# A change to a kernel

A Trainium2 kernel in raw Bass. Each change is traced through the code before it is run; then its result is given, and at the end why.

## The inputs

From the reference program:

~~~python
kernel_name = 'mk_gnn_preln_d2_gnn_r8_d3d61d'
~~~

The reference program's inputs, by name, type and shape:

~~~text
x: float32 [1250, 1024]
src: int32 [20000]
dst: int32 [20000]
edge_weight: float32 [20000]
L0_gnn_wenc: float32 [500, 1024]
L0_gnn_benc: float32 [500]
L0_gnn_wdec: float32 [1024, 500]
L0_gnn_bdec: float32 [1024]
L0_gnn_conv_weight: float32 [500, 500]
L0_gnn_lin_weight: float32 [500, 500]
L1_gnn_W: float32 [1024, 1024]
L1_gnn_b: float32 [1024]
~~~

## The kernel

This version passes the check below. Parts that the changes do not touch are left out, as marked.

~~~python
from contextlib import ExitStack
import concourse.bass as bass
from concourse import mybir
ALU = mybir.AluOpType
ACT = mybir.ActivationFunctionType
AX = mybir.AxisListType.X
F32 = mybir.dt.float32
F32R = mybir.dt.float32r
F16 = mybir.dt.float16
BF16 = mybir.dt.bfloat16
I32 = mybir.dt.int32
N = 1250
E = 20000
DIM = 1024
EMB = 500
PB = 125
NB = 10
FB = 4
KB = 8
NG = 5
GN = 250
# ... lines 22 to 29 left out
HW = NWIN // 2 + 1
# ... lines 31 to 38 left out
NXN = 6
# ... lines 40 to 44 left out
RA = R1 + 13120
A_SLOT = 10016
RC = RA + NG * A_SLOT
RH = RC + 25024
H_SLOT = 8000
RW = RH + NG * H_SLOT
# ... lines 51 to 53 left out
RX = RN + 4064
# ... lines 55 to 64 left out
class Signal:
    def __init__(self, sem, events, by=1):
# ... lines 67 to 69 left out
        self.values = {e: (i + 1) * by for i, e in enumerate(self.events)}
        self.n = 0
    def at(self, *event):
        return self.sem, self.values[event]
    def up(self, *event):
        assert self.events[self.n] == event, (self.events[self.n], event)
        self.n += 1
        return self.sem, self.by
# ... lines 78 to 81 left out
    def up(self):
        self.n += 1
        return self.sem, 1
    def now(self):
        return self.sem, self.n
def f32(ap):
    return ap.bitcast(F32)
def build(nc, x, src, dst, ew, dst_s, sd_rows, w_rows, wenc, benc, conv, lin, wdec, W, b, out):
# ... lines 90 to 92 left out
    def signal(name, events, by=1):
        return Signal(sem(name), events, by)
    def at(name, offset, shape, dt):
        return nc.alloc_sbuf_tensor_at(name, shape, dt, offset=SBUF0 + offset)
    small_at = [0]
    def small(name, shape, dt, width):
# ... lines 99 to 103 left out
        assert small_at[0] <= R1, small_at
# ... lines 105 to 117 left out
    col = {name: small(name, [128, NB], F32, 4) for name in
           ("ve", "sq", "ry", "rt", "rt2", "rstd", "nb", "sc2", "nb2", "degx", "deg", "dinv", "dsc", "dr",
            "va", "vx", "vb")}
    dq = small("dq", [128, NB, 3], F16, 2)
    edge_k = at("edge_k", R1, [128, 2, 2 * HW], BF16)
    edge_w = at("edge_w", R1 + 1024, [128, HW, 3, GB], BF16)
    iota_s = at("iota_s", R1 + 2560, [128, 128, GB], BF16)
    iota_m = iota_s[:, 0:KEYS, :]
    s_hot, m_hot = [], []
    for i, o in enumerate((R1 + 5088, RA + 4 * A_SLOT, RN + 4 * 4096)):
# ... lines 128 to 141 stand in the diff
    zlo = [at(f"zlo_{i}", RZ + i * Z_SLOT, [128, KB, GN], F32R) for i in range(2)]
    zhi = [at(f"zhi_{i}", RZ + i * Z_SLOT + 8000, [128, KB, GN], F32R) for i in range(2)]
    xn = [at(f"xn_{i}", RN + i * 4096 if i < 4 else RA + 3 * A_SLOT + (i - 4) * 4096, [128, DIM], F32) for i in range(NXN)]
    ra1 = RA + A_SLOT
    junk = at("junk", ra1, [128, 5, 500], BF16)
    wide = at("wide", RH + 4 * H_SLOT, [128, 2, DIM], BF16)
    d5 = at("d5", ra1 + 5024, [128, 500], I32)
    d16 = at("d16", ra1 + 7040, [128, 500], F16)
    o = ra1 + A_SLOT
# ... lines 151 to 153 left out
    assert 3072 + 6 * 1024 <= A_SLOT and 8192 <= A_SLOT
    o = RA
# ... lines 156 to 158 left out
    dinv_row = at("dinv_row", R1 + 8000, [128, N], F32)
    vjunk = at("vjunk", RX + 2 * A_SLOT, [128, N], BF16)
    assert RX + 2 * A_SLOT + 2500 <= REND
    cv32 = at("cv32", RN, [128, FB, EMB], F32)
    cvlo = at("cvlo", RN, [128, FB, EMB], F32R)
    cvhi = at("cvhi", RN + 8000, [128, FB, EMB], F32R)
    ln32 = at("ln32", RZ + Z_SLOT, [128, FB, EMB], F32)
    lnlo = at("lnlo", RZ + Z_SLOT, [128, FB, EMB], F32R)
    lnhi = at("lnhi", RZ + Z_SLOT + 8000, [128, FB, EMB], F32R)
# ... lines 168 to 178 stand in the diff
    bb = at("bb", RB, [128, DIM], F32)
    t32o = [RB + 4096, RB + 6144, R1 + 8192, R1 + 10240]
    t32 = [at(f"t32_{i}", t32o[i], [128, 512], F32) for i in range(4)]
    U_all = at("U_all", RH, [128, NG, KB, GN], F32)
    U_lo = at("U_lo", RH, [128, NG, KB, GN], F32R)
    U32, Ulo = ([a[:, u] for u in range(NG)] for a in (U_all, U_lo))
    RQ = RFREE + 3 * UNIT
# ... lines 186 to 196 left out
    Shi = [at(f"Shi_{i}", o, [128, 4, PB], F32R) for i, o in enumerate([RB + 2 * UNIT, RB + 3 * UNIT] + late[:4])]
    x1b = at("x1b", RG, [128, NB, DIM], F32)
    assert late[6] + UNIT <= RH and RB + 4 * UNIT <= REND
# ... lines 200 to 209 left out
    clt = [at(f"clt_{i}", o, [128, NB, PB], F16) for i, o in enumerate(
        (RFREE, RFREE + 2528, RH + 4 * H_SLOT, RH + 4 * H_SLOT + 2528))]
    assert RFREE + 2 * 2528 <= RC
    ps_all = ctx.enter_context(nc.psum_tensor("ps", [128, 8, 512], F32))
    ps = [ps_all[:, i, :] for i in range(8)]
    rows_d = nc.dram_tensor("rows_scratch", (2, N), F32).ap()
    dinv_d = nc.dram_tensor("dinv_scratch", (1, N), F32).ap()
    x1_d = nc.dram_tensor("x1_scratch", (NB, PB, DIM), F32).ap()
    c_d = nc.dram_tensor("c_scratch", (NT + 1, N), F16)
    clo_d = nc.dram_tensor("clo_scratch", (NB, PB, NB * PB), F16).ap()
    SLOTS = [("enc", g, f) for g in range(NG) for f in range(FB)] + [("conv", k) for k in range(NB)]
    NE = NG * FB
    SPLIT = 4 * GN // WD // BATCH
# ... lines 223 to 232 left out
    assert [i for h in hots for i in h] == list(range(NBATCH))
# ... lines 234 to 236 left out
        return range(i * BATCH, min(NWIN, (i + 1) * BATCH))
    WD_AT = ((0, 1), (2,), (3,), ())
    PAIRS = ((0, 1), (2, 3), (4,))
    SEQ = [("u", p, k) for p in range(len(PAIRS)) for k in range(KB)] + [("w", u, m) for u in range(NG) for m in ORDER]
    bank8 = {item: (2 + n) % 8 for n, item in enumerate(SEQ)}
    before8 = {item: SEQ[n - 8] if n >= 8 else None for n, item in enumerate(SEQ)}
    def turn_bank(k, h):
# ... lines 244 to 249 stand in the diff
        return [(i,) for i in range(n)]
    GF = [(g, f) for g in range(NG) for f in range(FB)]
    KC = [(k, c) for k in range(NB) for c in range(2)]
    d_d5 = signal("d_d5", [()], 16)
    d_xn = [signal(f"d_xn{i}", [(k,) for k in range(i, NB, NXN)], 16) for i in range(NXN)]
    d_we = [signal(f"d_we{f}", [()], 16) for f in range(FB)]
    d_be = signal("d_be", [()], 16)
# ... lines 257 to 260 left out
    d_drow = signal("d_drow", [()], 16)
    d_wd = signal("d_wd", [()], 16)
    d_c = signal("d_c", one(NB + 1), 16)
# ... lines 264 to 267 left out
    d_out = signal("d_out", [(u, half, c, i) for u in range(NG) for m, half, c in FINAL if (u, m) != (NG - 1, ORDER[-1])
# ... lines 269 to 279 left out
    norm_of = [n for n, (c0, c1) in enumerate(NORMS) for _ in range(c0, c1)]
# ... lines 281 to 291 left out
    enc_done = signal("enc_done", GF)
    hhi_ok = signal("hhi_ok", GF)
    hlo_ok = signal("hlo_ok", GF)
# ... lines 295 to 304 left out
    cvhi_ok = signal("cvhi_ok", one(2))
    cvlo_ok = signal("cvlo_ok", one(2))
    lnhi_ok = signal("lnhi_ok", [()])
    lnlo_ok = signal("lnlo_ok", [()])
    conv_done = signal("conv_done", one(NB))
    h2hi_ok = signal("h2hi_ok", one(NB))
    h2lo_ok = signal("h2lo_ok", one(NB))
# ... lines 312 to 322 stand in the diff
    sq_ok = signal("sq_ok", [()])
    dinv_ok = signal("dinv_ok", [()])
    va_ok = signal("va_ok", one(NB))
    wdhi_ok = signal("wdhi_ok", one(FB))
    wdlo_ok = signal("wdlo_ok", one(FB))
    dec_done = signal("dec_done", KC)
    x1_ok = signal("x1_ok", KC)
# ... lines 330 to 333 left out
    t32_ok = signal("t32_ok", KC)
# ... lines 335 to 342 left out
    W_SEQ = [e[1:] for e in SEQ if e[0] == "w"]
    S_ok = signal("S_ok", [(u, m) for u in range(NG) for m in (5, 2, 1, 6, 7)])
# ... lines 345 to 360 left out
    g_take = signal("g_take", [(k, what) for k in range(NB) for what in ("lo", "turn0", "turn1")])
# ... lines 362 to 365 left out
    clt_used = signal("clt_used", [("v", k) for k in range(NB)] + [("u", u) for u in range(NG)])
    vs, As, gs = Steps(sem("vector_step")), Steps(sem("scalar_step")), Steps(sem("general_step"))
    def sync(q):
# ... lines 369 to 393 left out
        with q.If(general > 0):
# ... lines 395 to 397 left out
            for i, (dest, s_ap) in enumerate(((ge_i[0:PB, 0, :], src), (ge_i[0:PB, 1, :], dst), (ge_w[0:PB, :], ew))):
# ... lines 399 to 404 left out
        q.dma_start(dinv_d[0].rearrange("(k p) -> p k", p=PB), col["dinv"][0:PB, :],
                    allow_slow_non_contiguous=True).then_inc(*d_dinv.up())
        q.wait_ge(*win_done.at(NWIN - 1))
        q.wait_ge(*settled.at())
        q.wait_ge(*d_dinv.at())
        q.dma_start(dinv_row[0:PB, :], dinv_d.to_broadcast([PB, N])).then_inc(*d_drow.up())
        for k in range(NB):
            q.wait_ge(*diagC.at(k))
            q.dma_start(c_d.ap()[k * PB:(k + 1) * PB, :], C[0:PB, k, :]).then_inc(*d_c.up(k))
# ... lines 414 to 420 stand in the diff
        q.wait_ge(*va_ok.at(NB - 1))
        q.wait_ge(*d_c.at(NB))
        for d in range(NB):
            q.dma_start(CT[:, d, :], bass.AP(tensor=c_d, offset=d * PB, ap=[[N, NT], [1, 128]]), transpose=True
                        ).then_inc(*d_ct.up(d))
        def load_clt(i, *event):
            q.dma_start(clt[i][0:PB].rearrange("p a c -> p (a c)"), clo_d[event[-1] * 2 + i % 2 if event[0] == "u" else event[-1]]
# ... lines 428 to 441 left out
        with q.If(general > 0):
            for u in range(NG):
# ... lines 444 to 450 left out
        for u in range(NG):
            for m, half, c in FINAL:
                k, cs = 2 * u + half, slice(512 * c, 512 * c + 512)
# ... lines 454 to 456 left out
                for i, (r0, r1) in enumerate(((0, 120), (120, PB))):
                    q.dma_start(out[k * PB + r0:k * PB + r1, cs], x1b[r0:r1, k, cs]).then_inc(*d_out.up(u, half, c, i))
        k = 2 * (NG - 1)
# ... lines 460 to 463 left out
        q.wait_ge(*d_out.at(NG - 1, 1, 0, 1))
# ... lines 465 to 467 left out
    def gpsimd(p):
# ... lines 469 to 474 left out
        for g in range(NG - 1):
            p.memset(f32(hhi[g][:, 0, :]), 1.0).then_inc(*one_row.up(g))
# ... lines 477 to 501 left out
        p.memset(f32(ouhi[0][:, 0, :]), 1.0).then_inc(*one_row0.up())
        p.wait_ge(*A_put.at(NU - 1))
        p.wait_ge(*made_v.at("loops"))
        for k in range(NB):
            d_ap = C[0:PB, k, k * PB:(k + 1) * PB]
            p.tensor_tensor(d_ap, d_ap, loops[0:PB, 0:PB], ALU.add).then_inc(*diagC.up(k))
        for k in range(NB - 1):
            for c in range(2):
                p.wait_ge(*t32_ok.at(k, c))
                cs = slice(512 * c, 512 * c + 512)
                p.tensor_tensor(glo[k][0:PB, cs], t32[(2 * k + c) % 4][0:PB, :], ghi[k][0:PB, cs], ALU.subtract
# ... lines 513 to 515 left out
        def row_sum(u, m):
            one_of, other, op = {5: ((0, 0), (0, 1), ALU.add), 2: ((1, 0), (1, 1), ALU.add), 1: ((0, 0), (1, 1), ALU.add),
                                 6: ((1, 0), (0, 0), ALU.subtract), 7: ((0, 1), (1, 1), ALU.subtract)}[m]
# ... lines 519 to 521 left out
        def row_lo(u, m):
            i = {3: 0, 4: 1}.get(m)
            of = S32[m][:, :, :] if i is None else quarter(u, i, i)
            o_ap = Slo[m][:, :, :] if i is None else Ulo[u][:, 4 * i:4 * i + 4, i * PB:i * PB + PB]
            p.wait_ge(*Shi_ok.at(u, m))
            p.tensor_tensor(o_ap, of, f32(Shi[W_SEQ.index((u, m)) % 6][:, :, :]), ALU.subtract).then_inc(*Slo_ok.up(u, m))
        p.wait_ge(*Blo_ok.at(3))
        p.wait_ge(*bias_ok.at(NB - 1))
        for u in range(NG):
# ... lines 531 to 547 left out
    def scalar(a):
# ... lines 549 to 558 left out
        def block_mean(k):
            a.wait_ge(*d_xn[k % NXN].at(k))
            a.activation(wide[0:PB, 0], xn[k % NXN][0:PB, :], ACT.Copy, scale=1.0 / DIM,
# ... lines 562 to 566 left out
        def wenc_hi(f):
            a.wait_ge(*d_we[f].at())
            a.activation(wehi[f][:, :, :], we32[f][:, :, :], ACT.Copy).then_inc(*whi_a.up(f))
        def z_relu(k, h):
            kw = dict(scale=col["rstd"][0:PB, k:k + 1], bias=col["nb"][0:PB, k:k + 1])
            part = xn[k % NXN][0:PB, 512 * h:512 * h + 512]
            a.wait_ge(*norm_ok.at(norm_of[k]))
            a.activation(part, part, ACT.Relu, **kw).then_inc(*relu_a.up(k, h))
# ... lines 575 to 582 left out
        def enc_sigmoid(s):
# ... lines 584 to 587 left out
            a.activation(h32[g][0:PB, f, :], ps[s % 3][0:PB, 0:GN], ACT.Sigmoid, bias=benc_t[0:PB, f:f + 1])
            if f == 0 and g < NG - 1:
                a.wait_ge(*one_row.at(g))
            a.activation(hhi[g][0:PB, f, :], ps[s % 3][0:PB, 0:GN], ACT.Sigmoid, bias=benc_t[0:PB, f:f + 1]
                         ).then_inc(*hhi_ok.up(g, f))
        def adj_evac(u):
            bank = 3 + u % 3
            v = ps[bank][0:PB, 0:500].rearrange("p (w x l a) -> p x a w l", w=WD, x=2, l=WD, a=NB)
            g, d0 = divmod(u * 25, GN)
            a.wait_ge(*win_done.at(u * WD + WD - 1))
            a.activation(C[0:PB, :, u * 25:u * 25 + 25].rearrange("p a (w l) -> p a w l", w=WD), v[:, 0], ACT.Copy)
            a.activation(A32[g][0:PB, :, d0:d0 + 25].rearrange("p a (w l) -> p a w l", w=WD), v[:, 1], ACT.Copy
                         ).then_inc(*A_put.up(u))
        def conv_evac_hi(k):
            a.wait_ge(*conv_done.at(k))
            a.activation(h2hi[0:PB, k, :], ps[(NE + k) % 3][0:PB, 0:EMB], ACT.Copy).then_inc(*h2hi_ok.up(k))
# ... lines 604 to 614 left out
        for s, slot in enumerate(SLOTS):
# ... lines 616 to 640 left out
            if s == 5:
                a.wait_ge(*key_turn.at(0))
                a.activation(edge_k[:, :, :].rearrange("p k (t w) -> p (k t) w", t=2),
                             ps[3][:, :].bitcast(BF16)[:, 0:512].rearrange("p (k w) -> p k w", w=128)[:, :, 0:HW], ACT.Copy
# ... lines 645 to 657 left out
            if s in (17, 18):
                js = slice(2 * s - 34, 2 * s - 32)
                a.wait_ge(*d_cv.at())
                a.activation(cvhi[:, js, :], cv32[:, js, :], ACT.Copy).then_inc(*cvhi_ok.up(s - 17))
            if s == 19:
                a.wait_ge(*d_lin.at())
                a.activation(lnhi[:, :, :], ln32[:, :, :], ACT.Copy).then_inc(*lnhi_ok.up())
            if slot[0] == "conv":
                conv_evac_hi(slot[1])
        def split_A(g, s0):
            if (g, s0) == (0, 0):
# ... lines 669 to 682 stand in the diff
                a.wait_ge(*deg_a.at(k - 2))
            a.activation(vjunk[0:PB, :], C[0:PB, k, :], ACT.Copy, accum_out=col["deg"][0:PB, k:k + 1]
# ... lines 685 to 704 stand in the diff
            a.wait_ge(*ve_ok.at(k))
            a.activation(col["sq"][0:PB, k:k + 1], col["ve"][0:PB, k:k + 1], ACT.Sqrt).then_inc(*sqk_ok.up(k))
        def norm2_apply(k):
            kw = dict(scale=col["sc2"][0:PB, k:k + 1], bias=col["nb2"][0:PB, k:k + 1])
            a.wait_ge(*nb2_ok.at(k))
            a.activation(ghi[k][0:PB, :], x1[0:PB, k, :], ACT.Relu, **kw).then_inc(*ghi_ok.up(k))
            for c in range(2):
# ... lines 712 to 720 left out
        def u_evac(p, k):
            us = PAIRS[p]
            a.wait_ge(*u_done.at(p, k))
            a.activation(U_all[:, us[0]:us[-1] + 1, k, :],
                         ps[bank8["u", p, k]][:, 0:len(us) * GN].rearrange("p (g n) -> p g n", n=GN), ACT.Copy
                         ).then_inc(*u_put.up(p, k))
        def W_hi(m):
# ... lines 728 to 734 left out
            a.activation(Bhi[m][:, :, :], B32[B_OF[m]][:, :, :], ACT.Copy).then_inc(*Bhi_ok.up(m))
        def row_hi(u, m):
# ... lines 737 to 746 left out
            a.activation(Shi[n % 6][:, :, :], of, ACT.Copy).then_inc(*Shi_ok.up(u, m))
# ... lines 748 to 763 left out
        for n, (u, m) in enumerate(W_SEQ):
            if n >= 4:
                row_hi(u, m)
        k = 2 * (NG - 1)
        for i in range(2):
            cs = slice(256 * i, 256 * i + 256)
            a.wait_ge(*half_ok.at(i))
            a.dma_start(out[k * PB + 120:(k + 1) * PB, cs], x1b[120:PB, k, cs]).then_inc(*d_side.up(i))
    def vector(v):
        v.memset(onesf[:, :], 1.0).then_inc(*made_v.up("ones"))
        v.memset(col["degx"][:, :], 0.0)
        v.memset(col["vx"][:, :], 0.0).then_inc(*vs.up())
        zeros = vs.now()
        v.wait_ge(*made_p.at("thr"))
        v.tensor_scalar(thr_half[:, :], thr[:, :], 0.5, None, ALU.subtract).then_inc(*made_v.up("thr_half"))
# ... lines 779 to 789 left out
        def find_windows(t):
            v.wait_ge(*counted.at(t))
            v.tensor_scalar(cnt[0:HW, t:t + 1], cnt[0:HW, t:t + 1], 0.5, NSAMP / 2 - 1.0, ALU.mult, ALU.add).then_inc(*vs.up())
            v.wait_ge(*vs.now())
            v.tensor_scalar(row_i[0:HW, t:t + 1], cnt[0:HW, t:t + 1], 0.0, None, ALU.max).then_inc(*row_ok.up(t))
        def with_eps(c0, c1, scale=1.0):
            return v.tensor_scalar(col["ve"][0:PB, c0:c1], mv[0:PB, c0:c1, 1], scale, EPS, ALU.mult, ALU.add)
        def norm_step(n):
            c0, c1 = NORMS[n]
            cs = slice(c0, c1)
            var, d = col["ve"][0:PB, cs], col["rstd"][0:PB, cs]
            y, t, t2 = (col[name][0:PB, cs] for name in ("ry", "rt", "rt2"))
# ... lines 802 to 805 left out
            elif c0 < 6:
                with_eps(c0, c0 + 1).then_inc(*vs.up())
                with_eps(c0 + 1, c1, 1.0 / DIM).then_inc(*vs.up())
            else:
                with_eps(c0, c1, 1.0 / DIM).then_inc(*vs.up())
            v.wait_ge(*vs.now())
            v.tensor_scalar(y.bitcast(I32), var.bitcast(I32), -0.5, float(0x5F3759DF), ALU.mult, ALU.add).then_inc(*vs.up())
            for new in (y, y, d):
                v.wait_ge(*vs.now())
                v.tensor_tensor(t, y, y, ALU.mult).then_inc(*vs.up())
                v.wait_ge(*vs.now())
                v.scalar_tensor_tensor(t2, t, -0.5, var, ALU.mult, ALU.mult).then_inc(*vs.up())
# ... lines 818 to 821 left out
            v.scalar_tensor_tensor(col["nb"][0:PB, cs], mv[0:PB, cs, 0], -1.0, d, ALU.mult, ALU.mult).then_inc(*norm_ok.up(n))
        def z_lo(k):
            g, i = divmod(k, 2)
            for h in range(2):
                o_ap = zlo[g % 2][:, 4 * h:4 * h + 4, i * PB:i * PB + PB]
# ... lines 827 to 830 left out
        def wenc_lo(f):
            v.wait_ge(*(whi_a if f else whi_p).at(f))
            v.tensor_tensor(welo[f][:, :, :], we32[f][:, :, :], f32(wehi[f][:, :, :]), ALU.subtract).then_inc(*wlo_ok.up(f))
# ... lines 834 to 863 left out
        def edge_keys():
            src_i = sdw[0:HW, :, 0, :]
            K = [k[0:HW] for k in kf]
            v.wait_ge(*d_gat[0].at())
            v.wait_ge(*d_gat[2].at())
            v.tensor_scalar(K[1], src_i, 1.0 / PB, -0.496, ALU.mult, ALU.add).then_inc(*vs.up())
# ... lines 870 to 872 left out
            v.tensor_scalar(K[3], K[1], MAGIC, None, ALU.add).then_inc(*vs.up())
# ... lines 874 to 877 left out
            v.tensor_scalar(K[1], K[3], MAGIC, None, ALU.subtract).then_inc(*vs.up())
            v.wait_ge(*vs.now())
            v.scalar_tensor_tensor(kb[0:HW, 0], K[1], -float(PB), K[0], ALU.mult, ALU.add).then_inc(*key_ok.up("s"))
            v.tensor_tensor(K[4], K[1], K[2], ALU.add).then_inc(*vs.up())
            v.wait_ge(*vs.now())
            v.tensor_copy(kb[0:HW, 1], K[4]).then_inc(*key_ok.up("key"))
            v.tensor_scalar(K[3], K[4], 0.0, None, ALU.is_ge).then_inc(*vs.up())
            v.wait_ge(*vs.now())
            v.scalar_tensor_tensor(K[5], K[4], float(KEYS), K[3], ALU.is_lt, ALU.mult).then_inc(*vs.up())
            v.wait_ge(*vs.now())
            v.tensor_reduce(got[0:HW, :], K[5].rearrange("p a e -> p (a e)"), AX, ALU.add).then_inc(*key_ok.up("got"))
        def edge_weights():
            K = [k[0:HW] for k in kf]
# ... lines 891 to 894 left out
            v.tensor_tensor(K[0], ww[0:HW], kb[0:HW, 2], ALU.subtract).then_inc(*vs.up())
            v.wait_ge(*vs.now())
            v.tensor_copy(kb[0:HW, 3], K[0]).then_inc(*vs.up())
            v.wait_ge(*vs.now())
            v.tensor_tensor(K[2], K[0], kb[0:HW, 3], ALU.subtract).then_inc(*vs.up())
            v.wait_ge(*vs.now())
            v.tensor_copy(kb[0:HW, 4], K[2]).then_inc(*key_ok.up("w"))
# ... lines 902 to 916 left out
        for s, slot in enumerate(SLOTS):
# ... lines 918 to 943 left out
            if s in (18, 19):
                js = slice(2 * s - 36, 2 * s - 34)
                v.wait_ge(*cvhi_ok.at(s - 18))
                v.tensor_tensor(cvlo[:, js, :], cv32[:, js, :], f32(cvhi[:, js, :]), ALU.subtract).then_inc(*cvlo_ok.up(s - 18))
# ... lines 948 to 951 left out
            if s == NE:
                v.wait_ge(*lnhi_ok.at())
                v.tensor_tensor(lnlo[:, :, :], ln32[:, :, :], f32(lnhi[:, :, :]), ALU.subtract).then_inc(*lnlo_ok.up())
# ... lines 955 to 961 left out
        with v.If(general > 0):
# ... lines 963 to 970 left out
            v.memset(loops[0:PB, :], 0.0).then_inc(*gs.up())
            v.wait_ge(*gs.now())
            v.tensor_copy(ge_f[0:PB, 0:2, :], ge_i[0:PB]).then_inc(*gs.up())
            for j in range(3):
                v.wait_ge(*gs.now())
                v.tensor_copy(ge_b[0:PB, :], ge_w[0:PB, :]).then_inc(*gs.up())
                v.wait_ge(*gs.now())
                v.tensor_copy(ge_f[0:PB, 2 + j, :], ge_b[0:PB, :]).then_inc(*gs.up())
                v.wait_ge(*gs.now())
                v.tensor_tensor(ge_w[0:PB, :], ge_w[0:PB, :], ge_f[0:PB, 2 + j, :], ALU.subtract).then_inc(*gs.up())
            v.wait_ge(*gs.now())
            lo = g_clo[0:PB].rearrange("p a c -> p (a c)")
            for k in range(NB):
                with v.Fori(0, CH) as i:
# ... lines 985 to 990 left out
                    for j in range(3):
                        ins = v.tensor_scalar(go_d[0:PB, 1 + j, :], gi_d[0:PB, :], d, ge_f[0:PB, 2 + j, bass.ds(i, 1)],
                                              ALU.is_equal, ALU.mult)
# ... lines 994 to 997 left out
                for g in range(NG):
                    bk, c0 = divmod(g * GN, 500)
                    v.tensor_copy(A32[g][0:PB, k, :], ps[3 + bk][0:PB, c0:c0 + GN])
                for bk, c0, c1 in BANKS:
                    v.tensor_copy(C[0:PB, k, c0:c1], ps[bk][0:PB, 0:c1 - c0]).then_inc(*gs.up())
                    v.wait_ge(*gs.now())
                    ins = v.tensor_tensor(lo[:, c0:c1], ps[bk][0:PB, 0:c1 - c0], C[0:PB, k, c0:c1], ALU.subtract)
                ins.then_inc(*g_take.up(k, "lo"))
                v.wait_ge(*g_take.at(k, "lo"))
                v.wait_ge(*zeros)
                v.tensor_reduce(col["degx"][0:PB, k:k + 1], lo, AX, ALU.add).then_inc(*gs.up())
# ... lines 1009 to 1015 left out
            v.wait_ge(*g_take.at(NB - 1, "turn1"))
            v.wait_ge(*gs.now())
            v.memset(got[:, :], 0.0).then_inc(*settled.up())
        h2lo_ok.n = h2lo_ok.values[NB - 2,] - 1
        settled.n = 0
        with v.Else():
            v.memset(got[:, :], 0.0).then_inc(*settled.up())
# ... lines 1023 to 1058 stand in the diff
                v.tensor_tensor(deg, col["deg"][0:PB, :], col["degx"][0:PB, :], ALU.add).then_inc(*dr_ok.up())
                v.wait_ge(*sq_ok.at())
                v.reciprocal(y, col["sq"][0:PB, :]).then_inc(*vs.up())
                v.wait_ge(*vs.now())
                v.tensor_tensor(t, y, y, ALU.mult).then_inc(*vs.up())
                v.wait_ge(*vs.now())
                v.tensor_tensor(t2, t, deg, ALU.mult).then_inc(*vs.up())
                v.wait_ge(*vs.now())
                v.tensor_scalar(t, t2, -0.5, 1.5, ALU.mult, ALU.add).then_inc(*vs.up())
                v.wait_ge(*vs.now())
                v.tensor_tensor(col["dinv"][0:PB, :], t, y, ALU.mult).then_inc(*dinv_ok.up())
                v.wait_ge(*dinv_ok.at())
                v.tensor_scalar(col["dsc"][0:PB, :], col["dinv"][0:PB, :], 1.0 / GSCALE, None, ALU.mult).then_inc(*vs.up())
        dsc_ready = vs.now()
        with v.If(general > 0):
            v.memset(ps[7][0:PB, 0:32], 0.0).then_inc(*gs.up())
            v.tensor_scalar(col["dr"][0:PB, :], col["dinv"][0:PB, :], GSCALE, None, ALU.mult).then_inc(*gs.up())
            for j in range(3):
                v.wait_ge(*gs.now())
                ins = v.tensor_copy(dq[0:PB, :, j], col["dr"][0:PB, :])
                if j < 2:
                    ins.then_inc(*gs.up())
                    v.wait_ge(*gs.now())
                    v.tensor_tensor(col["dr"][0:PB, :], col["dr"][0:PB, :], dq[0:PB, :, j], ALU.subtract).then_inc(*gs.up())
# ... lines 1083 to 1085 left out
            v.tensor_reduce(col["dr"][0:PB, :], ps[7][0:PB, 0:30].rearrange("p (k j) -> p k j", j=3), AX, ALU.add
                            ).then_inc(*gs.up())
            v.wait_ge(*gs.now())
            v.tensor_scalar(col["vx"][0:PB, :], col["dr"][0:PB, :], 1.0 / GSCALE, None, ALU.mult).then_inc(*gs.up())
            v.wait_ge(*gs.now())
        v.wait_ge(*va_ok.at(NB - 1))
        v.tensor_tensor(col["vx"][0:PB, :], col["va"][0:PB, :], col["vx"][0:PB, :], ALU.add).then_inc(*vs.up())
        v.wait_ge(*vs.now())
        v.tensor_tensor(col["vb"][0:PB, :], col["vx"][0:PB, :], col["dinv"][0:PB, :], ALU.mult).then_inc(*vs.up())
        vb_ready = vs.now()
        def residual(k, c):
# ... lines 1097 to 1099 left out
            v.tensor_tensor(r, r, ps[dec_bank(k, c)][0:PB, 0:512], ALU.add).then_inc(*x1_ok.up(k, c))
        def norm2_stats(k, c):
            v.wait_ge(*x1_ok.at(k, c))
            return v.bn_stats(stats[0:PB, k, c, :], x1[0:PB, k, 512 * c:512 * c + 512])
        def norm2_step(k, n):
            ks = slice(k, k + 1)
            y, t, t2, var, r, s2 = (col[name][0:PB, ks] for name in ("ry", "rt", "rt2", "ve", "rstd", "sc2"))
            if n == 0:
                v.wait_ge(*sqk_ok.at(k))
                v.reciprocal(y, col["sq"][0:PB, ks]).then_inc(*vs.up())
            else:
                v.wait_ge(*step_done[0])
            if n == 1:
                v.tensor_tensor(t, y, y, ALU.mult).then_inc(*vs.up())
            if n == 2:
                v.tensor_tensor(t2, t, var, ALU.mult).then_inc(*vs.up())
            if n == 3:
                v.tensor_scalar(t, t2, -0.5, 1.5, ALU.mult, ALU.add).then_inc(*vs.up())
            if n == 4:
                v.tensor_tensor(r, t, y, ALU.mult).then_inc(*vs.up())
            if n == 5:
                v.tensor_scalar(s2, r, col["dinv"][0:PB, ks], GSCALE, ALU.mult, ALU.mult).then_inc(*vs.up())
            if n == 6:
                v.scalar_tensor_tensor(col["nb2"][0:PB, ks], mv[0:PB, k, 0:1], -1.0, s2, ALU.mult, ALU.mult
# ... lines 1124 to 1148 left out
        for c in range(2):
            cs = slice(512 * c, 512 * c + 512)
            v.wait_ge(*t32_ok.at(k, c))
            v.tensor_tensor(glo[k][0:PB, cs], t32[(2 * k + c) % 4][0:PB, :], ghi[k][0:PB, cs], ALU.subtract
# ... lines 1153 to 1156 left out
        for k in range(NB):
            v.wait_ge(*(glo_p.at(k, 1) if k < NB - 1 else glo_v.at(k, 1)))
            v.scalar_tensor_tensor(x1[0:PB, k, :], bb[0:PB, :], col["vb"][0:PB, k:k + 1], x1[0:PB, k, :], ALU.mult, ALU.add
                                   ).then_inc(*bias_ok.up(k))
        v.tensor_scalar(col["dr"][0:PB, :], col["dsc"][0:PB, :], -1.0, None, ALU.mult).then_inc(*vs.up())
# ... lines 1162 to 1164 left out
        def W_lo(m):
            v.wait_ge(*Bhi_ok.at(m))
            v.tensor_tensor(Blo[m][:, :, :], B32[B_OF[m]][:, :, :], f32(Bhi[m][:, :, :]), ALU.subtract
# ... lines 1168 to 1170 left out
        W_sum(1, "S1", "B11", "B22", ALU.add)
# ... lines 1172 to 1198 left out
        for i, done in enumerate((half_done.at(), w_done.at(*LAST))):
            r = x1b[0:PB, k, 256 * i:256 * i + 256]
            v.wait_ge(*done)
            v.scalar_tensor_tensor(r, ps[(bank8[("w", *LAST)] + i) % 8][0:PB, 256 * i:256 * i + 256], col["dsc"][0:PB, k:k + 1], r,
                                   ALU.mult, ALU.add).then_inc(*half_ok.up(i))
    def tensor(t):
        def mm(o_ap, lhsT, rhs, start, stop):
            return t.matmul(o_ap, lhsT, rhs, start=start, stop=stop)
# ... lines 1207 to 1232 left out
        def enc(s, ws):
            g, f = SLOTS[s][1:]
            i = g % 2
            o_ap = slot_bank(s)[0:PB, 0:GN]
# ... lines 1237 to 1258 left out
        def first_hi(f):
            o_ap = slot_bank(f)[0:PB, 0:GN]
            t.wait_ge(*(whi_a if f else whi_p).at(f))
            for k in range(KB):
                mm(o_ap, wehi[f][:, k, :], zhi[0][:, k, :], k == 0, False)
                mm(o_ap, wehi[f][:, k, :], zlo[0][:, k, :], False, False)
        def first_lo(f):
            t.wait_ge(*wlo_ok.at(f))
            for k in range(KB):
                ins = mm(ps[f % 3][0:PB, 0:GN], welo[f][:, k, :], zhi[0][:, k, :], False, k == KB - 1)
            ins.then_inc(*enc_done.up(0, f))
        def conv_block(s, ws):
# ... lines 1271 to 1273 left out
            o_ap = slot_bank(s)[0:PB, 0:EMB]
            if k == 0:
                t.wait_ge(*cvhi_ok.at(1))
            for j in range(FB):
                L, H = hlo[g][0:PB, j, n0:n0 + PB], hhi[g][0:PB, j, n0:n0 + PB]
                if i == 0:
                    t.wait_ge(*hhi_ok.at(g, j))
                mm(o_ap, H, cvhi[0:PB, j, :], j == 0, False)
                if (k, j) == (0, 0):
                    t.wait_ge(*cvlo_ok.at(1))
                mm(o_ap, H, cvlo[0:PB, j, :], False, False)
                if i == 0:
                    t.wait_ge(*hlo_ok.at(g, j))
                ins = mm(o_ap, L, cvhi[0:PB, j, :], False, j == FB - 1)
# ... lines 1288 to 1292 left out
        def adj_window(w):
# ... lines 1294 to 1301 left out
            S, bank = s_hot[r][:, q, :, g], ps[3 + u % 3]
            o_a = bank[:, 100 * pos + KEYS:100 * pos + 100]
            mm(bank[:, 100 * pos:100 * pos + 100], S, m_hot[r][:, q, 0:2, :, g], True, False)
# ... lines 1305 to 1308 left out
        for r in range(5):
            ins = mm(ps[r][0:HW, 0:500], identh[0:5, r:r + 1].to_broadcast([5, HW]), d16[0:5, :], True, True)
        ins.then_inc(*spread.up())
        for _ in range(WARM):
            mm(ps[7][:, 0:128], identh[:, :], identh[:, :], True, True)
# ... lines 1314 to 1316 left out
        for s, slot in enumerate(SLOTS):
# ... lines 1318 to 1329 left out
            if s == 5:
                for n, (bank, kinds) in enumerate(((3, (0, 1)), (4, (2, 3, 4)))):
                    view = ps[bank][:, :].bitcast(BF16)
# ... lines 1333 to 1335 left out
                    for m, kind in enumerate(kinds):
# ... lines 1337 to 1340 left out
                mm(ps[5][0:1, 0:1], got[0:HW, 0:1], onesf[0:HW, 0:1], True, True).then_inc(*got_sum.up())
        t.wait_ge(*flag_ok.at())
        general = t.value_load(flag[0:1, 0:1])
        def count_again():
# ... lines 1345 to 1348 left out
            for k in range(NB):
                if k:
                    t.wait_ge(*g_take.at(k - 1, "turn1"))
                for bk, c0, c1 in BANKS:
                    for half in range(2):
                        mm(ps[bk + 3 * half][0:PB, 0:c1 - c0], gz[0:PB, 0:PB], gz[0:PB, 0:c1 - c0], True, False)
                bk, c0 = divmod(k * PB, 500)
                mm(ps[bk][0:PB, c0:c0 + PB], identb[0:PB, 0:PB], identb[0:PB, 0:PB], False, False).then_inc(g_empty, 1)
                with t.Fori(0, CH):
                    t.wait_ge(g_full, 1)
                    t.sem_clear(g_full)
                    for bk, c0, c1 in BANKS:
                        mm(ps[bk][0:PB, 0:c1 - c0], go_s[0:PB, 0:PB], go_d[0:PB, 0, c0:c1], False, False)
                        for j in range(3):
                            ins = mm(ps[3 + bk][0:PB, 0:c1 - c0], go_s[0:PB, 0:PB], go_d[0:PB, 1 + j, c0:c1], False, False)
                    ins.then_inc(g_empty, 1)
                for bk, c0, c1 in BANKS:
                    for half in range(2):
                        ins = mm(ps[bk + 3 * half][0:PB, 0:c1 - c0], gz[0:PB, 0:PB], gz[0:PB, 0:c1 - c0], False, True)
                ins.then_inc(*g_sums.up(k, "sum"))
                t.wait_ge(*g_take.at(k, "lo"))
                for half in range(2):
                    view = ps[6 + half][0:PB, :].bitcast(F16).rearrange("p (j c) -> p j c", c=128)[:, :, 0:PB]
# ... lines 1372 to 1377 stand in the diff
                t.wait_ge(*oulo_ok.at(*GF[n - 6]))
            elif n < 3:
# ... lines 1380 to 1409 stand in the diff
                    agg_edges(g, fo)
        def degrees_extra():
            t.wait_ge(*g_dq.at())
            for k in range(NB):
                i = k % 2
                t.wait_ge(*clt_in[i].at("v", k))
                for d in range(NB):
                    ins = mm(ps[7][0:PB, 3 * k:3 * k + 3], clt[i][0:PB, d, :], dq[0:PB, d, :], d == 0, d == NB - 1)
                ins.then_inc(*clt_used.up("v", k))
        def decode():
# ... lines 1420 to 1426 stand in the diff
                    for j in range(FB):
                        K = PB + 1 if j == 0 else PB
                        H, L = ouhi[g][0:K, j, ns], oulo[g][0:PB, j, ns]
                        if m == 0:
# ... lines 1431 to 1441 stand in the diff
            if b4 is None:
                if bank < 6:
                    t.wait_ge(*x1_ok.at(*KC[18 + bank if bank < 2 else 12 + bank]))
            else:
                t.wait_ge(*(u_put.at(*b4[1:]) if b4[0] == "u" else last_term(*b4[1:])))
            return ps[bank]
        def u_mm(k, bank, p, d):
            us = PAIRS[p]
            o_ap, ct = bank[:, 0:len(us) * GN], CT[0:PB, d, us[0] * GN:(us[-1] + 1) * GN]
            ks = slice(k * 128, (k + 1) * 128)
            if p == 0:
                t.wait_ge(*ghi_ok.at(d))
            mm(o_ap, ghi[d][0:PB, ks], ct, d == 0, False)
            if p == 0:
                t.wait_ge(*(glo_p.at(d, 1) if d < NB - 1 else glo_v.at(d, 1)))
            return mm(o_ap, glo[d][0:PB, ks], ct, False, d == NB - 1)
        def u_extra(p, ks, banks):
            for n, u in enumerate(PAIRS[p]):
                for i in range(2):
                    t.wait_ge(*clt_in[2 * n + i].at("u", u))
                for k in ks:
                    for i in range(2):
                        for d in range(NB):
                            for part in (ghi, glo):
                                ins = mm(banks[k][:, n * GN + i * PB:n * GN + (i + 1) * PB],
                                         part[d][0:PB, k * 128:(k + 1) * 128], clt[2 * n + i][0:PB, d, :], False, False)
                if ks[-1] == KB - 1:
                    ins.then_inc(*clt_used.up("u", u))
        def u_group(p, extra):
# ... lines 1471 to 1481 left out
            for k in range(KB):
                bank = bank_of(("u", p, k))
                for d in range(NB - 1):
                    u_mm(k, bank, p, d)
                if extra:
                    u_extra(p, [k], {k: bank})
                u_mm(k, bank, p, NB - 1).then_inc(*u_done.up(p, k))
        def w_product(u, m):
            o_ap = bank_of(("w", u, m))[0:PB, 0:512]
            H = Shi[W_SEQ.index((u, m)) % 6]
            i = {3: 0, 4: 1}.get(m)
            L = Slo[m] if i is None else Ulo[u][:, 4 * i:4 * i + 4, i * PB:i * PB + PB]
# ... lines 1494 to 1496 left out
            for j in range(4):
                mm(o_ap, H[:, j, :], Bhi[m][:, j, :], j == 0, False)
            if u == 0:
                t.wait_ge(*Blo_ok.at(m))
            for j in range(4):
                mm(o_ap, H[:, j, :], Blo[m][:, j, :], False, False)
            t.wait_ge(*Slo_ok.at(u, m))
            for j in range(4):
                ins = mm(o_ap, L[:, j, :], Bhi[m][:, j, :], False, j == 3)
            ins.then_inc(*w_done.up(u, m))
        def last_product(u, m):
            H, L = Shi[W_SEQ.index((u, m)) % 6], Slo[m]
# ... lines 1509 to 1513 left out
            for i, done in enumerate((half_done, w_done)):
                cs, bank = slice(256 * i, 256 * i + 256), banks[i]
                for j in range(4):
                    mm(bank[0:PB, cs], H[:, j, :], Bhi[m][:, j, cs], j == 0, False)
                    mm(bank[0:PB, cs], H[:, j, :], Blo[m][:, j, cs], False, False)
                    ins = mm(bank[0:PB, cs], L[:, j, :], Bhi[m][:, j, cs], False, j == 3)
# ... lines 1520 to 1535 left out
        for done in (agg_done, dec_done, u_done, w_done, half_done):
# ... lines 1537 to 1602 left out
~~~

## The check

Each version is built for the chip and then run in the instruction-level simulator with its race detector on. The run must end, and the outputs must be finite and agree with the reference within bounds. A version can fail by a data race, a semaphore race, a deadlock, NaN or inf, wrong values, a read of memory that it has not written, or a refusal by the build. The simulator fills memory that was never written with NaN and refuses most reads of bytes that still belong to an earlier tile.

## Change 1, to the kernel above

~~~diff
--- before.py
+++ after.py
@@ -128,14 +128,15 @@
         s_hot.append(at(f"s_hot{i}", o, [128, BATCH // GB, 128, GB], BF16))
         m_hot.append(at(f"m_hot{i}", o + 2048, [128, BATCH // GB, 4, KEYS, GB], BF16))
     assert R1 + 5088 + 5248 <= RA and 5248 <= A_SLOT and RN + 4 * 4096 + 5248 <= REND
-    A32 = [at(f"A32_{g}", RA + g * A_SLOT, [128, NB, GN], F32) for g in range(NG)]
-    Alo = [at(f"Alo_{g}", RA + g * A_SLOT, [128, NB, GN], F32R) for g in range(NG)]
+    A_all = at("A_all", RA, [128, NG, A_SLOT // 4], F32)
+    A_lo = at("A_lo", RA, [128, NG, A_SLOT // 4], F32R)
+    A32, Alo = ([a[:, g, 0:NB * GN].rearrange("p (k n) -> p k n", n=GN) for g in range(NG)] for a in (A_all, A_lo))
     C = at("C", RC, [128, NB, N], F16)
     CT = at("CT", RH - NB * 2 * NT, [128, NB, NT], F16)
     assert RFREE + 2 * 2528 <= RH - NB * 2 * NT
     h32 = [at(f"h32_{g}", RH + g * H_SLOT, [128, FB, GN], F32) for g in range(NG)]
-    hlo = [at(f"hlo_{g}", RH + g * H_SLOT, [128, FB, GN], F32R) for g in range(NG)]
-    hhi = [at(f"hhi_{g}", RH + g * H_SLOT + 4000, [128, FB, GN], F32R) for g in range(NG)]
+    h_all = at("h_all", RH, [128, NG, 2, FB, GN], F32R)
+    hlo, hhi = ([h_all[:, g, i] for g in range(NG)] for i in range(2))
     we32 = [at(f"we32_{f}", RW + f * 8000, [128, KB, PB], F32) for f in range(FB)]
     welo = [at(f"welo_{f}", RW + f * 8000, [128, KB, PB], F32R) for f in range(FB)]
     wehi = [at(f"wehi_{f}", RW + f * 8000 + 4000, [128, KB, PB], F32R) for f in range(FB)]
@@ -168,11 +169,14 @@
     h2hi = at("h2hi", RW, [128, NB, EMB], F32R)
     h2lo = at("h2lo", RW + 20000, [128, NB, EMB], F32R)
     Ahi = [at(f"Ahi_{i}", RX + i * A_SLOT, [128, NB, GN], F32R) for i in range(2)]
+    Ahi_last = at("Ahi_last", RC, [128, 2, NB, GN], F32R)
     oulo = [at("oulo_0", R1, [128, FB, GN], F32R)] + hlo[:NG - 1]
     ouhi = [at("ouhi_0", R1 + 4000, [128, FB, GN], F32R)] + hhi[:NG - 1]
     wd32 = at("wd32", RA, [128, FB, DIM], F32)
     wdlo = at("wdlo", RA, [128, FB, DIM], F32R)
-    wdhi = at("wdhi", RA + 2 * A_SLOT, [128, FB, DIM], F32R)
+    wdhi = [at(f"wdhi_{j}", o, [128, DIM], F32R) for j, o in enumerate(
+        [RA + 16384 + j * 4096 for j in range(3)] + [RH + 4 * H_SLOT])]
+    assert 16384 + 3 * 4096 <= 3 * A_SLOT
     x1 = at("x1", RW, [128, NB, DIM], F32)
     ghi = [at(f"ghi_{i}", RG + i * 4096, [128, DIM], F16) for i in range(NB)]
     glo = [at(f"glo_{i}", RG + i * 4096 + 2048, [128, DIM], F16) for i in range(NB)]
@@ -244,6 +248,14 @@
         return 5 - h if k in (1, 3) else 6 + h
     def agg_bank(g, fo):
         return (g * FB + fo) % 6
+    def agg_put(g, fo):
+        return ps[agg_bank(min(g, NG - 2), fo)][0:PB, GN:2 * GN] if g == NG - 1 else ps[agg_bank(g, fo)][0:PB, 0:GN]
+    def A_hi(g):
+        return Ahi[g % 2] if g < NG - 2 else Ahi_last[:, g - (NG - 2)]
+    AGG = [(g, fo, (g,) if g < NG - 2 else (g, g + 1),
+            [(g + 1, 5 * fo)] if g + 1 < NG - 2 and fo < 2 else
+            [(n, 5 * fo - 5) for n in (NG - 2, NG - 1)] if g + 1 == NG - 2 and fo in (1, 2) else [])
+           for g in range(NG - 1) for fo in range(FB)]
     def dec_bank(k, c):
         return (2 * k + c) % 6
     def one(n):
@@ -312,11 +324,13 @@
     settled = signal("settled", [()])
     one_row0 = signal("one_row0", [()])
     diagC = signal("diagC", one(NB))
-    ahi_ok = signal("ahi_ok", [(g, q) for g in range(NG) for q in (0, 5)])
-    alo_ok = signal("alo_ok", [(g, q) for g in range(NG) for q in (0, 5)])
-    agg_done = signal("agg_done", GF)
-    ouhi_ok = signal("ouhi_ok", GF)
-    oulo_ok = signal("oulo_ok", GF)
+    A_PARTS = [(g, q) for g in range(NG - 2) for q in (0, 5)] + [(g, q) for q in (0, 5) for g in (NG - 2, NG - 1)]
+    ahi_ok = signal("ahi_ok", A_PARTS)
+    alo_ok = signal("alo_ok", A_PARTS)
+    agg_done = signal("agg_done", GF[:-FB])
+    OU_PARTS = GF[:(NG - 2) * FB] + [(g, fo) for fo in range(FB) for g in (NG - 2, NG - 1)]
+    ouhi_ok = signal("ouhi_ok", OU_PARTS)
+    oulo_ok = signal("oulo_ok", OU_PARTS)
     deg_a = signal("deg_a", [(k,) for k in range(0, NB, 2)])
     deg_v = signal("deg_v", [(k,) for k in range(1, NB, 2)])
     dr_ok = signal("dr_ok", [()])
@@ -414,7 +428,7 @@
         q.dma_start(c_d.ap()[N:NT + 1, :], C[0:NT + 1 - N, 0, :]).then_inc(*d_c.up(NB))
         q.wait_ge(*agg_done.at(1, FB - 1))
         q.dma_start(wd32[:, :, :], wdec).then_inc(*d_wd.up())
-        q.wait_ge(*agg_done.at(NG - 1, FB - 1))
+        q.wait_ge(*agg_done.at(NG - 2, FB - 1))
         for k in range(NB):
             q.dma_start(x1[:, k, :], x[k]).then_inc(*d_x1[k].up("x"))
         q.dma_start(bb[0:PB, :], b.to_broadcast([PB, DIM])).then_inc(*d_bb.up())
@@ -669,14 +683,17 @@
                 a.wait_ge(*A_put.at(NU - 1))
                 a.wait_ge(*settled.at())
                 a.wait_ge(*conv_done.at(NB - 1))
-            if g >= 2:
-                a.wait_ge(*agg_done.at(g - 2, FB - 1))
-            a.activation(Ahi[g % 2][0:PB, s0:s0 + 5, :], A32[g][0:PB, s0:s0 + 5, :], ACT.Copy).then_inc(*ahi_ok.up(g, s0))
+            if g == 2:
+                a.wait_ge(*agg_done.at(0, FB - 1))
+            if g > 2:
+                a.wait_ge(*va_ok.at(NB - 1))
+                a.wait_ge(*d_c.at(NB))
+            a.activation(A_hi(g)[0:PB, s0:s0 + 5, :], A32[g][0:PB, s0:s0 + 5, :], ACT.Copy).then_inc(*ahi_ok.up(g, s0))
         def agg_evac(g, fo):
             if (g, fo) == (0, 0):
                 a.wait_ge(*one_row0.at())
-            a.wait_ge(*agg_done.at(g, fo))
-            a.activation(ouhi[g][0:PB, fo, :], ps[agg_bank(g, fo)][0:PB, 0:GN], ACT.Copy).then_inc(*ouhi_ok.up(g, fo))
+            a.wait_ge(*agg_done.at(min(g, NG - 2), fo))
+            a.activation(ouhi[g][0:PB, fo, :], agg_put(g, fo), ACT.Copy).then_inc(*ouhi_ok.up(g, fo))
         def degree(k):
             a.wait_ge(*diagC.at(k))
             if k >= 2:
@@ -685,20 +702,20 @@
                          ).then_inc(*deg_a.up(k))
         split_A(0, 0)
         split_A(0, 5)
-        for g in range(NG):
-            for fo in range(FB):
-                agg_evac(g, fo)
-                if g + 1 < NG and fo < 2:
-                    split_A(g + 1, 5 * fo)
-                if g == 0:
-                    for k in range(fo * 4, min(NB, fo * 4 + 4), 2):
-                        degree(k)
-                if g == NG - 1:
-                    if fo == 0:
-                        a.wait_ge(*d_wd.at())
-                    for j in WD_AT[fo]:
-                        a.activation(wdhi[:, j, :], wd32[:, j, :], ACT.Copy).then_inc(*wdhi_ok.up(j))
+        for g, fo, groups, parts in AGG:
+            for n in groups:
+                agg_evac(n, fo)
+            for part in parts:
+                split_A(*part)
             if g == 0:
+                for k in range(fo * 4, min(NB, fo * 4 + 4), 2):
+                    degree(k)
+            if g == NG - 2:
+                if fo == 0:
+                    a.wait_ge(*d_wd.at())
+                for j in WD_AT[fo]:
+                    a.activation(wdhi[j][:, :], wd32[:, j, :], ACT.Copy).then_inc(*wdhi_ok.up(j))
+            if (g, fo) == (0, FB - 1):
                 a.wait_ge(*dr_ok.at())
                 a.activation(col["sq"][0:PB, :], col["dr"][0:PB, :], ACT.Sqrt).then_inc(*sq_ok.up())
         def norm2_root(k):
@@ -1023,36 +1040,36 @@
             last_lo()
         def split_A(g, s0):
             v.wait_ge(*ahi_ok.at(g, s0))
-            v.tensor_tensor(Alo[g][0:PB, s0:s0 + 5, :], A32[g][0:PB, s0:s0 + 5, :], f32(Ahi[g % 2][0:PB, s0:s0 + 5, :]),
+            v.tensor_tensor(Alo[g][0:PB, s0:s0 + 5, :], A32[g][0:PB, s0:s0 + 5, :], f32(A_hi(g)[0:PB, s0:s0 + 5, :]),
                             ALU.subtract).then_inc(*alo_ok.up(g, s0))
         def agg_evac(g, fo):
             v.wait_ge(*ouhi_ok.at(g, fo))
-            v.tensor_tensor(oulo[g][0:PB, fo, :], ps[agg_bank(g, fo)][0:PB, 0:GN], f32(ouhi[g][0:PB, fo, :]), ALU.subtract
+            v.tensor_tensor(oulo[g][0:PB, fo, :], agg_put(g, fo), f32(ouhi[g][0:PB, fo, :]), ALU.subtract
                             ).then_inc(*oulo_ok.up(g, fo))
         split_A(0, 0)
         split_A(0, 5)
-        for g in range(NG):
-            for fo in range(FB):
-                agg_evac(g, fo)
-                if g + 1 < NG and fo < 2:
-                    split_A(g + 1, 5 * fo)
-                if g == 0:
-                    for k in range(fo * 4 + 1, min(NB, fo * 4 + 4), 2):
-                        v.wait_ge(*diagC.at(k))
-                        v.tensor_reduce(col["deg"][0:PB, k:k + 1], C[0:PB, k, :], AX, ALU.add).then_inc(*deg_v.up(k))
-                if g == 1:
-                    if fo == 0:
-                        v.wait_ge(*d_drow.at())
-                    for k in range(3 * fo, min(NB, 3 * fo + 3)):
-                        if k:
-                            v.wait_ge(*va_ok.at(k - 1))
-                        v.tensor_tensor_reduce(vjunk[0:PB, :], C[0:PB, k, :], dinv_row[0:PB, :], 1.0, 0.0, ALU.mult, ALU.add,
-                                               col["va"][0:PB, k:k + 1]).then_inc(*va_ok.up(k))
-                if g == NG - 1:
-                    for j in WD_AT[fo]:
-                        v.wait_ge(*wdhi_ok.at(j))
-                        v.tensor_tensor(wdlo[:, j, :], wd32[:, j, :], f32(wdhi[:, j, :]), ALU.subtract).then_inc(*wdlo_ok.up(j))
+        for g, fo, groups, parts in AGG:
+            for n in groups:
+                agg_evac(n, fo)
+            for part in parts:
+                split_A(*part)
             if g == 0:
+                for k in range(fo * 4 + 1, min(NB, fo * 4 + 4), 2):
+                    v.wait_ge(*diagC.at(k))
+                    v.tensor_reduce(col["deg"][0:PB, k:k + 1], C[0:PB, k, :], AX, ALU.add).then_inc(*deg_v.up(k))
+            if g == 1:
+                if fo == 0:
+                    v.wait_ge(*d_drow.at())
+                for k in range(3 * fo, min(NB, 3 * fo + 3)):
+                    if k:
+                        v.wait_ge(*va_ok.at(k - 1))
+                    v.tensor_tensor_reduce(vjunk[0:PB, :], C[0:PB, k, :], dinv_row[0:PB, :], 1.0, 0.0, ALU.mult, ALU.add,
+                                           col["va"][0:PB, k:k + 1]).then_inc(*va_ok.up(k))
+            if g == NG - 2:
+                for j in WD_AT[fo]:
+                    v.wait_ge(*wdhi_ok.at(j))
+                    v.tensor_tensor(wdlo[:, j, :], wd32[:, j, :], f32(wdhi[j][:, :]), ALU.subtract).then_inc(*wdlo_ok.up(j))
+            if (g, fo) == (0, FB - 1):
                 y, t, t2, deg = (col[name][0:PB, :] for name in ("ry", "rt", "rt2", "dr"))
                 v.wait_ge(*deg_a.at(NB - 2))
                 v.wait_ge(*deg_v.at(NB - 1))
@@ -1372,6 +1389,9 @@
                     for j in range(5):
                         ins = t.transpose(view[:, j, :], g_clo[0:PB, 5 * half + j, :], identh[0:PB, 0:PB])
                     ins.then_inc(*g_sums.up(k, f"turn{half}"))
+        def agg_sums(g, fo):
+            bank = ps[agg_bank(g, fo)]
+            return bank[0:PB, 0:GN] if g < NG - 2 else bank[0:PB, 0:2 * GN].rearrange("p (g n) -> p g n", n=GN)
         def agg_lin(g, fo):
             n = g * FB + fo
             if n >= 6:
@@ -1380,30 +1400,36 @@
                 t.wait_ge(*h2lo_ok.at(7 + n))
             else:
                 t.wait_ge(*A_put.at(NU - 1))
-            o_ap, fs = ps[n % 6][0:PB, 0:GN], slice(fo * PB, fo * PB + PB)
+            o_ap, fs = agg_sums(g, fo), slice(fo * PB, fo * PB + PB)
             if n == 0:
                 t.wait_ge(*lnhi_ok.at())
             for j in range(FB):
-                H, L = hhi[g][0:PB, j, :], hlo[g][0:PB, j, :]
+                gs = g if g < NG - 2 else slice(g, NG)
+                H, L = h_all[0:PB, gs, 1, j, :], h_all[0:PB, gs, 0, j, :]
                 mm(o_ap, lnhi[0:PB, j, fs], H, j == 0, False)
                 mm(o_ap, lnhi[0:PB, j, fs], L, False, False)
                 if (n, j) == (0, 0):
                     t.wait_ge(*lnlo_ok.at())
                 mm(o_ap, lnlo[0:PB, j, fs], H, False, False)
         def agg_edges(g, fo):
-            o_ap, fs = ps[agg_bank(g, fo)][0:PB, 0:GN], slice(fo * PB, fo * PB + PB)
+            o_ap, fs = agg_sums(g, fo), slice(fo * PB, fo * PB + PB)
+            last = g if g < NG - 2 else NG - 1
             for k in range(NB):
                 hi, lo = h2hi[0:PB, k, fs], h2lo[0:PB, k, fs]
+                if g < NG - 2:
+                    H, L = Ahi[g % 2][0:PB, k, :], Alo[g][0:PB, k, :]
+                else:
+                    H, L = Ahi_last[0:PB, :, k, :], A_lo[0:PB, g:NG, k * GN:(k + 1) * GN]
                 if k % 5 == 0 and fo == 0:
-                    t.wait_ge(*ahi_ok.at(g, k))
-                mm(o_ap, hi, Ahi[g % 2][0:PB, k, :], False, False)
+                    t.wait_ge(*ahi_ok.at(last, k))
+                mm(o_ap, hi, H, False, False)
                 if k % 5 == 0 and fo == 0:
-                    t.wait_ge(*alo_ok.at(g, k))
-                mm(o_ap, hi, Alo[g][0:PB, k, :], False, False)
-                ins = mm(o_ap, lo, Ahi[g % 2][0:PB, k, :], False, k == NB - 1)
+                    t.wait_ge(*alo_ok.at(last, k))
+                mm(o_ap, hi, L, False, False)
+                ins = mm(o_ap, lo, H, False, k == NB - 1)
             ins.then_inc(*agg_done.up(g, fo))
         def aggregate():
-            for g in range(NG):
+            for g in range(NG - 1):
                 for fo in range(FB):
                     agg_lin(g, fo)
                 for fo in range(FB):
@@ -1420,7 +1446,7 @@
             for k in range(NB):
                 for c in range(2):
                     m = 2 * k + c
-                    t.wait_ge(*(x1_ok.at(*KC[m - 6]) if m >= 6 else oulo_ok.at(*GF[18 + m if m < 2 else 12 + m])))
+                    t.wait_ge(*(x1_ok.at(*KC[m - 6]) if m >= 6 else oulo_ok.at(*((NG - 1, m) if m < FB else (NG - 3, m - 2)))))
                     g, i = divmod(k, 2)
                     ns, cs = slice(i * PB, i * PB + PB), slice(512 * c, 512 * c + 512)
                     o_ap = ps[dec_bank(k, c)][0:PB, 0:512]
@@ -1431,11 +1457,11 @@
                             t.wait_ge(*wdhi_ok.at(j))
                         if c == 0 and i == 0:
                             t.wait_ge(*oulo_ok.at(g, j))
-                        mm(o_ap, H, wdhi[0:K, j, cs], j == 0, False)
+                        mm(o_ap, H, wdhi[j][0:K, cs], j == 0, False)
                         if m == 0:
                             t.wait_ge(*wdlo_ok.at(j))
                         mm(o_ap, H, wdlo[0:K, j, cs], False, False)
-                        ins = mm(o_ap, L, wdhi[0:PB, j, cs], False, j == FB - 1)
+                        ins = mm(o_ap, L, wdhi[j][0:PB, cs], False, j == FB - 1)
                     ins.then_inc(*dec_done.up(k, c))
         def bank_of(item):
             b4, bank = before8[item], bank8[item]
~~~

### Trace

**Step 1. Inventory, in diff order.**
- A32/Alo become views of `A_all`/`A_lo` at RA. hlo/hhi become views of `h_all` at RH.
- `Ahi_last` is new at RC, over C. wdhi becomes four tiles: three at RA+16384 and up, one at RH+4*H_SLOT.
- `agg_put`, `A_hi` and `AGG` are new. Groups 3 and 4 share banks.
- `A_PARTS` and `OU_PARTS` set new event orders. `agg_done` loses group 4.
- Sync waits on `agg_done.at(NG - 2, FB - 1)` before loading x1.
- Scalar and vector loops run over AGG. `split_A` gets new waits.
- Tensor: agg_lin and agg_edges use a 500-column moving operand for g=3, aggregate makes four trips, and decode has a new bank wait and new wdhi indexing.

**Step 2. Do the new views name the same bytes?**
One h_all group is 2\*4\*250 = 2000 fp32 = 8000 bytes = H_SLOT. Index 0 (lo) is at 0 and index 1 (hi) at 4000, as before. A_SLOT//4 = 2504 elements, times 4 = 10016. The view takes 0:2500 and splits it into 10 by 250. `U_all` is already sliced as `a[:, u]` and then indexed further, so the form is one the kernel uses. The `one_row` memset of `hhi[g][:, 0, :]` still lands at the slot's byte 4000. Same bytes.

**Step 3. Event orders.**
AGG parts: g=0 gives (1,0),(1,5) and g=1 gives (2,0),(2,5). For g=2, fo=0 gives none (g+1 is 3), fo=1 gives (3,0),(4,0), and fo=2 gives (3,5),(4,5). g=3 gives none. With the two opening calls for group 0, this equals A_PARTS. Evacuations run (0,0)..(2,3), then (3,0),(4,0),(3,1),(4,1) and so on, which is OU_PARTS. `agg_done` has 16 events, and `for g in range(NG - 1)` makes 16. No `up` assertion trips.

**Step 4. Does Ahi_last overwrite live C?**
It takes 2\*10\*250\*4 = 20000 bytes, under C's 25024. C's readers are scalar `degree`, the vector deg reduces, the va reduces and the c_d DMAs. Scalar now waits on `va_ok.at(NB - 1)` and `d_c.at(NB)`. The second is 11\*16 = 176, the full total, so all eleven DMAs have landed. Vector reaches va at g=1 only after waiting on `deg_a.at(NB - 2)` and `deg_v.at(NB - 1)` at (0,3), and each va waits for the previous one, so va_ok(9) covers the degrees. The gpsimd diagonal adds are covered by diagC, which the DMAs wait on. The general branch's C writes precede `settled`, awaited at (0,0). C is dead.

**Step 5. Does CT overwrite Ahi_last early?**
CT ends at RH and covers RC. Its DMAs stand after `q.wait_ge(*agg_done.at(NG - 2, FB - 1))` on the sync queue. That is the last aggregate matmul. Tensor waited for every alo_ok before it, so the vector reads of Ahi_last are finished too.

**Step 6. Could the new waits close a cycle?**
Scalar at (2,1) waits for va_ok(9). Vector issues that at (1,3), after evacuating (1,3) and with d_drow. Sync needs dinv for d_drow, and dinv is made at (0,3). The d_c DMAs precede sync's wait on agg_done(1,3). Tensor's agg_lin(3,fo) has n=12..15 and waits on oulo of GF[6..9], ending at (2,1). Edges of g=2 need only parts (2,0),(2,5), so agg_done(2,2) does not depend on splits of 3 or 4. Edges of g=3 wait on (4,0) and then (4,5), each counted after its group 3 partner. No cycle.

**Step 7. Ahi[0] reuse.**
Split (2,\*) writes Ahi[0] after `agg_done.at(0, FB - 1)`. Ahi[1] is written once, for g=1. The removed waits for g=3,4 guarded slots no longer reused.

**Step 8. wdhi placement.**
wd32 covers RA..RA+16384 and is loaded after agg_done(1,3), when slots 0 and 1 are dead. wdhi[0] is 16384..20480, [1] ends at 24576, [2] at 28672. These lie in slots 1 and 2 (end 30048), below slot 3's live Alo. They are written at (3,0) and (3,1), after agg_done(3,0), when Alo[2] is dead.

wdhi[3] sits on h slot 4, which g=3's agg_lin reads. It is written at (3,2) after agg_done(3,2). All four agg_lin precede the first agg_edges, and matmuls complete in program order. `oulo`/`ouhi` use `hlo[:NG - 1]`/`hhi[:NG - 1]`, so slot 4 has no later output. U_all covers that slot only after u_done, beyond decode. clt[2] shares it in the general branch, whose loading waits are left out. Whether the drawn input enters that branch is not printed either.

All 128 rows of wdhi[j] are written, including bias row 125 used with K=126.

**Step 9. Does output over h inputs collide?**
ouhi[4] is hhi[3], a moving operand of combined agg_lin. Its first write waits on agg_done(3,0), after all agg_lin. Row 125 of ones remains. ouhi[3] is hhi[2], dead by then.

**Step 10. Matmul legality and accumulation.**
Moving `h_all[0:PB, 3:5, 1, j, :]` is [125,2,250] with group step 2000. `A_lo[0:PB, 3:5, k*GN:...]` has step 2504, and `Ahi_last[0:PB, :, k, :]` also gives [125,2,250]. Partitions come from dim 0 alone. Output is 500 fp32 = 2000 bytes, inside one 2 KiB bank. One group per bank, with start at j=0 over both halves, so no second start clears it. The halves return by `GN:2 * GN` for g=4 and `0:GN` for g=3, matching group order.

**Step 11. PSUM reuse.**
g=3 uses banks 12..15 mod 6 = 0..3. agg_lin n=12 waits on (1,2), which was n=6 in bank 0; n=15 waits on (2,1), bank 3. Decode m=0..3 waits on oulo(4,m), counted after (3,m), so both halves are drained. m=4,5 wait on (2,2),(2,3), which were n=10,11 in banks 4,5. All six check out.

**Step 12. Two readers of one bank.**
After `ouhi_ok(3,fo)`, vector reads columns 0:250 while scalar may read 250:500 of the same bank for (4,fo). Nothing orders them. The Trainium skill's PSUM page says ScalarE-read with VectorE-read in one bank and quadrant raises a collision on the chip. The columns are disjoint and both are reads, so no value depends on order. A byte-level race detector has nothing to report, while one that counts read pairs per bank would. This stays open as the main risk.

**Step 13. Weighing.**
Orders, lifetimes, shapes and bank waits hold. The riskiest new write is Ahi_last over C, closed by `a.wait_ge(*va_ok.at(NB - 1))` and `a.wait_ge(*d_c.at(NB))`. The remaining doubts are the read-read overlap of step 12, which would show as B, and the unseen clt loading. The forecast is a pass.

Verdict before the run: it passes the check (chance of passing: 77 in 100).

### Result

The version failed with a data race.

~~~text
PsumBankConflict: PSUM bank conflict (core 0): DVE READ(ps) and the earlier Activation READ(ps) both use PSUM bank 0, partitions 0-31, and nothing orders them: the earlier instruction is Activation instruction #240 and engine DVE is only synchronized with Activation instructions through #239.
Prior Instruction I-1163 : ACT Activation wait:S[agg_done]>=13 out=[dt.float32r@h_all_97_set+7000:[[10000, 125], [1, 250]]] in=[dt.float32@ps_set+250:[[4096, 125], [1, 250]], 0, 1, 0] func=ActivationFunctionType.Copy  update:S[ouhi_ok]++1
Current Instruction I-2726 : DVE TensorTensor wait:S[ouhi_ok]>=13 out=[dt.float32r@h_all_97_set+4000:[[10000, 125], [1, 250]]] in=[dt.float32@ps_set:[[4096, 125], [1, 250]], dt.float32@h_all_97_set+5000:[[10000, 125], [1, 250]]] op=AluOpType.subtract  update:S[oulo_ok]++1
~~~

## Trying a fix

Step 12 found it. The prior line is Activation's read for (4,0), at `ps_set+250`; the current one is DVE's for (3,0), at `ps_set`. DVE's wait for 13 in `ouhi_ok` covers only (3,0), Activation #239, leaving #240 unordered in bank 0.

~~~diff
--- before.py
+++ after.py
@@ -1044,5 +1044,5 @@
                             ALU.subtract).then_inc(*alo_ok.up(g, s0))
         def agg_evac(g, fo):
-            v.wait_ge(*ouhi_ok.at(g, fo))
+            v.wait_ge(*ouhi_ok.at(g if g < NG - 2 else NG - 1, fo))
             v.tensor_tensor(oulo[g][0:PB, fo, :], agg_put(g, fo), f32(ouhi[g][0:PB, fo, :]), ALU.subtract
                             ).then_inc(*oulo_ok.up(g, fo))
~~~

For groups 3 and 4 the vector wait becomes 14, 16, 18 and 20, so both scalar reads of a shared bank finish before either vector read, in all four banks. No event is added. Scalar's second evacuation waits only on `agg_done`, already reached, so no cycle forms. The first fault may have hidden another: `wdhi[3]` shares slot 4 with `clt[2]`, whose loading waits are left out. That risk is modest. Chance of passing: 86 in 100.

The patched version passed the check.

The run confirms the wait on `NG - 1`; it was simulated, not run on a chip. The patch cures the fault: Scalar's two reads of each shared bank finish before Vector's first. It gives up the overlap of Vector's group 3 subtraction with Scalar's group 4 evacuation, and keeps the rest of the change. The run does not show whether the general branch, where `clt[2]` and `clt[3]` both meet `wdhi[3]`, was entered; the waits that guard their loading are in lines left out.

## Why change 1 failed

The Trainium skill's PSUM page sets the rule by bank × quadrant: two engines may not access one at the same time, reads against reads included. On a chip such a pair raises `PSUM_COLLISION`, status 1004, and returns mostly wrong data, disjoint columns included. Before the change each (g, fo) had a bank to itself among its neighbours, so Scalar's next evacuation read another bank while Vector read this one.

The trace in hindsight. Step 12 reached the exact pair and wrote "Nothing orders them", then discounted it: "The columns are disjoint and both are reads, so no value depends on order." That contradicts the rule the step had just cited, since colliding readers on the chip mostly get wrong data. It left open whether the detector works by byte or by bank, and the forecast then took the favourable case. The result shows that the check reports an unordered read pair on one bank as a data race.

Step 11 checked only the reuse of banks by matmuls, so its "All six check out" does not cover the two evacuating engines. Step 13 says that "bank waits hold", which is false for the Vector wait of group 3. It should have ranked step 12 as a finding and forecast a failure. Step 8 names only `clt[2]` as sharing slot 4 with `wdhi[3]`; by the printed offsets `clt[3]`, which starts 2528 bytes into that slot, overlaps the 4096 bytes of `wdhi[3]` too. Step 3, whose event order the patched version relies on, holds on recount.

To carry over. When a change packs two results into one PSUM bank that Scalar and Vector both evacuate, check that waits order each Vector access against each Scalar access of that bank × quadrant, in either direction, disjoint columns and read-read pairs included.
